# Renumbering the x_high/x_low slots so three features of the next batch half are split early, with matching changes to the schedule head and the GpSimd setup order

A Trainium2 kernel in raw Bass, reviewed for correctness before it was run.

## The reference

~~~python
import numpy as np
import jax
import jax.numpy as jnp
def _softmax(x, axis=-1):
    return jax.nn.softmax(x, axis=axis)
def _gelu(x):
    return jax.nn.gelu(x, approximate=True)
def _silu(x):
    return jax.nn.silu(x)
def _sigmoid(x):
    return jax.nn.sigmoid(x)
def _layernorm(x, axis=-1, eps=1e-05):
    m = jnp.mean(x, axis=axis, keepdims=True)
    v = jnp.var(x, axis=axis, keepdims=True)
    return (x - m) / jnp.sqrt(v + eps)
def _scatter_add(tgt, idx, src, axis=0):
    return tgt.at[idx].add(src)
def _segment_sum(src, seg, n):
    return jax.ops.segment_sum(src, seg, n)
kernel_name = 'mk_dlrm_tower_d1_rec_r8_e80de9'
def setup_inputs(seed: int=0):
    np.random.seed(seed)
    _w = jnp.asarray
    def _rec_inputs():
        import jax
        import jax.numpy as jnp
        _tk = jax.random.key(seed)
        dense_ctx = jax.random.normal(jax.random.fold_in(_tk, 190), (1024, 16), jnp.float32)
        ids = jnp.stack([jax.random.randint(jax.random.fold_in(_tk, 200 + f), (1024,), 0, v, jnp.int32) for f, v in enumerate([125000, 125000, 1000, 1000, 1250, 125000, 12500, 1250, 1250, 1000, 12500, 1250, 1250, 1000, 1000, 1000, 1250, 12500, 1000, 1250, 12500, 1000, 12500, 1000, 1250, 1000, 1000, 12500, 1000, 1250, 1000, 1000])], axis=1)
        tbl_0 = 0.05 * jax.random.normal(jax.random.fold_in(_tk, 500 + 0), (125000, 64), jnp.float32)
        tbl_1 = 0.05 * jax.random.normal(jax.random.fold_in(_tk, 500 + 1), (125000, 64), jnp.float32)
        tbl_2 = 0.05 * jax.random.normal(jax.random.fold_in(_tk, 500 + 2), (1000, 64), jnp.float32)
        tbl_3 = 0.05 * jax.random.normal(jax.random.fold_in(_tk, 500 + 3), (1000, 64), jnp.float32)
        tbl_4 = 0.05 * jax.random.normal(jax.random.fold_in(_tk, 500 + 4), (1250, 64), jnp.float32)
        tbl_5 = 0.05 * jax.random.normal(jax.random.fold_in(_tk, 500 + 5), (125000, 64), jnp.float32)
        tbl_6 = 0.05 * jax.random.normal(jax.random.fold_in(_tk, 500 + 6), (12500, 64), jnp.float32)
        tbl_7 = 0.05 * jax.random.normal(jax.random.fold_in(_tk, 500 + 7), (1250, 64), jnp.float32)
        tbl_8 = 0.05 * jax.random.normal(jax.random.fold_in(_tk, 500 + 8), (1250, 64), jnp.float32)
        tbl_9 = 0.05 * jax.random.normal(jax.random.fold_in(_tk, 500 + 9), (1000, 64), jnp.float32)
        tbl_10 = 0.05 * jax.random.normal(jax.random.fold_in(_tk, 500 + 10), (12500, 64), jnp.float32)
        tbl_11 = 0.05 * jax.random.normal(jax.random.fold_in(_tk, 500 + 11), (1250, 64), jnp.float32)
        tbl_12 = 0.05 * jax.random.normal(jax.random.fold_in(_tk, 500 + 12), (1250, 64), jnp.float32)
        tbl_13 = 0.05 * jax.random.normal(jax.random.fold_in(_tk, 500 + 13), (1000, 64), jnp.float32)
        tbl_14 = 0.05 * jax.random.normal(jax.random.fold_in(_tk, 500 + 14), (1000, 64), jnp.float32)
        tbl_15 = 0.05 * jax.random.normal(jax.random.fold_in(_tk, 500 + 15), (1000, 64), jnp.float32)
        tbl_16 = 0.05 * jax.random.normal(jax.random.fold_in(_tk, 500 + 16), (1250, 64), jnp.float32)
        tbl_17 = 0.05 * jax.random.normal(jax.random.fold_in(_tk, 500 + 17), (12500, 64), jnp.float32)
        tbl_18 = 0.05 * jax.random.normal(jax.random.fold_in(_tk, 500 + 18), (1000, 64), jnp.float32)
        tbl_19 = 0.05 * jax.random.normal(jax.random.fold_in(_tk, 500 + 19), (1250, 64), jnp.float32)
        tbl_20 = 0.05 * jax.random.normal(jax.random.fold_in(_tk, 500 + 20), (12500, 64), jnp.float32)
        tbl_21 = 0.05 * jax.random.normal(jax.random.fold_in(_tk, 500 + 21), (1000, 64), jnp.float32)
        tbl_22 = 0.05 * jax.random.normal(jax.random.fold_in(_tk, 500 + 22), (12500, 64), jnp.float32)
        tbl_23 = 0.05 * jax.random.normal(jax.random.fold_in(_tk, 500 + 23), (1000, 64), jnp.float32)
        tbl_24 = 0.05 * jax.random.normal(jax.random.fold_in(_tk, 500 + 24), (1250, 64), jnp.float32)
        tbl_25 = 0.05 * jax.random.normal(jax.random.fold_in(_tk, 500 + 25), (1000, 64), jnp.float32)
        tbl_26 = 0.05 * jax.random.normal(jax.random.fold_in(_tk, 500 + 26), (1000, 64), jnp.float32)
        tbl_27 = 0.05 * jax.random.normal(jax.random.fold_in(_tk, 500 + 27), (12500, 64), jnp.float32)
        tbl_28 = 0.05 * jax.random.normal(jax.random.fold_in(_tk, 500 + 28), (1000, 64), jnp.float32)
        tbl_29 = 0.05 * jax.random.normal(jax.random.fold_in(_tk, 500 + 29), (1250, 64), jnp.float32)
        tbl_30 = 0.05 * jax.random.normal(jax.random.fold_in(_tk, 500 + 30), (1000, 64), jnp.float32)
        tbl_31 = 0.05 * jax.random.normal(jax.random.fold_in(_tk, 500 + 31), (1000, 64), jnp.float32)
        _rk = jax.random.fold_in(_tk, 7)
        W_top1 = 0.0428746 * jax.random.normal(jax.random.fold_in(_tk, 801), (544, 512), jnp.float32)
        W_top2 = 0.0441942 * jax.random.normal(jax.random.fold_in(_tk, 802), (512, 256), jnp.float32)
        W_top3 = 0.0625 * jax.random.normal(jax.random.fold_in(_tk, 803), (256, 1), jnp.float32)
        b_top1 = jnp.zeros((512,), jnp.float32)
        b_top2 = jnp.zeros((256,), jnp.float32)
        return (dense_ctx, ids, tbl_0, tbl_1, tbl_2, tbl_3, tbl_4, tbl_5, tbl_6, tbl_7, tbl_8, tbl_9, tbl_10, tbl_11, tbl_12, tbl_13, tbl_14, tbl_15, tbl_16, tbl_17, tbl_18, tbl_19, tbl_20, tbl_21, tbl_22, tbl_23, tbl_24, tbl_25, tbl_26, tbl_27, tbl_28, tbl_29, tbl_30, tbl_31, W_top1, b_top1, W_top2, b_top2, W_top3)
    dense_ctx, ids, tbl_0, tbl_1, tbl_2, tbl_3, tbl_4, tbl_5, tbl_6, tbl_7, tbl_8, tbl_9, tbl_10, tbl_11, tbl_12, tbl_13, tbl_14, tbl_15, tbl_16, tbl_17, tbl_18, tbl_19, tbl_20, tbl_21, tbl_22, tbl_23, tbl_24, tbl_25, tbl_26, tbl_27, tbl_28, tbl_29, tbl_30, tbl_31, W_top1, b_top1, W_top2, b_top2, W_top3 = _rec_inputs()
    def _L0_rec_setup():
        import jax, jax.numpy as jnp
        import numpy as np
        B, F, D = (512, 32, 64)
        II, JJ = np.triu_indices(F, k=1)
        P = II.shape[0]
        key = jax.random.key(seed)
        kx, kk = jax.random.split(key)
        x = jax.random.normal(kx, (B, F, D), dtype=jnp.float32)
        kernels = jax.random.normal(kk, (P, D, D), dtype=jnp.float32) * 0.001
        return {'x': x, 'kernels': kernels}
    _L0_rec_all = _L0_rec_setup()
    _L0_rec_in = {k: v for k, v in _L0_rec_all.items() if k in ('kernels',)}
    del _L0_rec_all
    return {'dense_ctx': dense_ctx, 'ids': ids, 'tbl_0': tbl_0, 'tbl_1': tbl_1, 'tbl_2': tbl_2, 'tbl_3': tbl_3, 'tbl_4': tbl_4, 'tbl_5': tbl_5, 'tbl_6': tbl_6, 'tbl_7': tbl_7, 'tbl_8': tbl_8, 'tbl_9': tbl_9, 'tbl_10': tbl_10, 'tbl_11': tbl_11, 'tbl_12': tbl_12, 'tbl_13': tbl_13, 'tbl_14': tbl_14, 'tbl_15': tbl_15, 'tbl_16': tbl_16, 'tbl_17': tbl_17, 'tbl_18': tbl_18, 'tbl_19': tbl_19, 'tbl_20': tbl_20, 'tbl_21': tbl_21, 'tbl_22': tbl_22, 'tbl_23': tbl_23, 'tbl_24': tbl_24, 'tbl_25': tbl_25, 'tbl_26': tbl_26, 'tbl_27': tbl_27, 'tbl_28': tbl_28, 'tbl_29': tbl_29, 'tbl_30': tbl_30, 'tbl_31': tbl_31, 'W_top1': W_top1, 'b_top1': b_top1, 'W_top2': W_top2, 'b_top2': b_top2, 'W_top3': W_top3, 'L0_rec_kernels': _L0_rec_in['kernels']}
def reference(dense_ctx, ids, tbl_0, tbl_1, tbl_2, tbl_3, tbl_4, tbl_5, tbl_6, tbl_7, tbl_8, tbl_9, tbl_10, tbl_11, tbl_12, tbl_13, tbl_14, tbl_15, tbl_16, tbl_17, tbl_18, tbl_19, tbl_20, tbl_21, tbl_22, tbl_23, tbl_24, tbl_25, tbl_26, tbl_27, tbl_28, tbl_29, tbl_30, tbl_31, W_top1, b_top1, W_top2, b_top2, W_top3, L0_rec_kernels):
    import jax
    import jax.numpy as jnp
    def _L0_rec_ref(x, kernels):
        import jax, jax.numpy as jnp
        import numpy as np
        B, F, D = (512, 32, 64)
        II, JJ = np.triu_indices(F, k=1)
        P = II.shape[0]
        z = jnp.sum(x, axis=-1)
        xi = x[:, II, :]
        xj = x[:, JJ, :]
        outer = jnp.einsum('bpd,pde,bpe->bp', xi, kernels, xj)
        return jnp.concatenate([z, outer], axis=1)
    e = jnp.stack([tbl_0[ids[:, 0]], tbl_1[ids[:, 1]], tbl_2[ids[:, 2]], tbl_3[ids[:, 3]], tbl_4[ids[:, 4]], tbl_5[ids[:, 5]], tbl_6[ids[:, 6]], tbl_7[ids[:, 7]], tbl_8[ids[:, 8]], tbl_9[ids[:, 9]], tbl_10[ids[:, 10]], tbl_11[ids[:, 11]], tbl_12[ids[:, 12]], tbl_13[ids[:, 13]], tbl_14[ids[:, 14]], tbl_15[ids[:, 15]], tbl_16[ids[:, 16]], tbl_17[ids[:, 17]], tbl_18[ids[:, 18]], tbl_19[ids[:, 19]], tbl_20[ids[:, 20]], tbl_21[ids[:, 21]], tbl_22[ids[:, 22]], tbl_23[ids[:, 23]], tbl_24[ids[:, 24]], tbl_25[ids[:, 25]], tbl_26[ids[:, 26]], tbl_27[ids[:, 27]], tbl_28[ids[:, 28]], tbl_29[ids[:, 29]], tbl_30[ids[:, 30]], tbl_31[ids[:, 31]]], axis=1)
    z = _L0_rec_ref(e, L0_rec_kernels)
    z = z.reshape(z.shape[0], -1)
    h = jnp.concatenate([z, dense_ctx], axis=1)
    h = jnp.maximum(h @ W_top1 + b_top1, 0.0)
    h = jnp.maximum(h @ W_top2 + b_top2, 0.0)
    y = h @ W_top3
    return y
_drawn_inputs = setup_inputs
def setup_inputs(seed=0):
    import zlib
    import numpy as np
    out = dict(_drawn_inputs(seed))
    spreads = {'b_top1': (0.0, 0.1), 'b_top2': (0.0, 0.1)}
    factors = {'L0_rec_kernels': 64.0}
    for name, (base, spread) in spreads.items():
        noise = np.random.default_rng([zlib.crc32(name.encode()), seed]).standard_normal(out[name].shape)
        drawn = base * np.exp(spread * noise) if base else spread * noise
        out[name] = jnp.asarray(drawn.astype(out[name].dtype))
    for name, factor in factors.items():
        out[name] = (out[name] * factor).astype(out[name].dtype)
    return out
~~~

## The kernel before

This version passed the check below.

~~~python
import concourse.bass as bass
from concourse import mybir
from contextlib import ExitStack
PART = 128
B = 1024
F = 32
D = 64
NF = F // 2
DENSE = 16
H1, H2 = 512, 256
HB = 512
HALVES = B // HB
BT = HB // PART
GROUP = 4
ROWS = 32
PER_Z = GROUP * (ROWS // 2)
DENSE_ROW = 8
def tile_order():
    order = []
    for i in range(F - 2, -1, -1):
        ms = list(range((i + 1) // 2, NF))
        order += [(i, m) for m in (ms if i % 2 else ms[::-1])]
    return order
TILES = tile_order()
UNITS = len(TILES) // 2
for _u in range(UNITS):
    if TILES[2 * _u][1] > TILES[2 * _u + 1][1]:
        TILES[2 * _u], TILES[2 * _u + 1] = TILES[2 * _u + 1], TILES[2 * _u]
Z_TILES = len(TILES) // PER_Z + 1
K_COLS = len(TILES) * PART
K_CHUNK = 1024
K_HALF = K_CHUNK // 2
K_CHUNKS = K_COLS // K_CHUNK
TILES_A_CHUNK = K_CHUNK // PART
def z_row(t):
    g = t // GROUP
    return t // PER_Z, ROWS * (t % GROUP) + 2 * (g % (ROWS // 2))
def build(nc, ids, tables, kmat, dense_t, w1, b1, w2, b2, w3, out):
    fp32, fp32r, i32 = mybir.dt.float32, mybir.dt.float32r, mybir.dt.int32
    ALU, ACT = mybir.AluOpType, mybir.ActivationFunctionType
    T_SLOTS = 3
    P_SLOTS = 4
    X_SLOTS = 4
    XA_SLOTS = 4
    K_SLOTS = 3
    PAIR_ROWS = 2 * D
    K_AHEAD = 4
    N1, N2 = H1 // PART, H2 // PART
    z_dram = nc.dram_tensor("z_scratch", (Z_TILES, PART, B), fp32, kind="Internal").ap()
    with ExitStack() as ctx:
        def sb(name, shape, dt=fp32):
            return ctx.enter_context(nc.sbuf_tensor(name, shape, dt))
        def sem(name):
            return ctx.enter_context(nc.semaphore(name))
        k_split = sb("k_split", [PART, K_COLS], fp32r)
        x2 = sb("x2", [PART, NF, HB])
        k_raw = sb("k_raw", [PART, K_SLOTS, K_HALF])
        prod = sb("prod", [PART, P_SLOTS, 2 * HB])
        x_high = sb("x_high", [PART, XA_SLOTS, HB], fp32r)
        x_low = sb("x_low", [PART, XA_SLOTS, HB], fp32r)
        x_nat = sb("x_nat", [PART, X_SLOTS, BT, PAIR_ROWS])
        z_out = sb("z_out", [PART, HB])
        ids_all = sb("ids_all", [PART, HALVES * BT * F], i32)
        ids_now = sb("ids_now", [PART, BT * F], i32)
        ident = sb("ident", [PART, PART])
        SEL0 = ROWS - 2
        select = sb("select", [PART, SEL0 + ROWS])
        b1_sb = sb("b1_sb", [PART, N1])
        b2_sb = sb("b2_sb", [PART, N2])
        w3_sb = sb("w3_sb", [PART, N2])
        t_ps = ctx.enter_context(nc.psum_tensor("t_ps", [PART, T_SLOTS, 2 * HB], fp32))
        z_ps = ctx.enter_context(nc.psum_tensor("z_ps", [PART, HB], fp32))
        xt_ps = ctx.enter_context(nc.psum_tensor("xt_ps", [PART, HB], fp32))
        h1_sb = prod[:, :, :].rearrange("p s (t b) -> p (s t) b", b=HB)
        h2_sb = x2[:, 0:HALVES * N2, :]
        y_sb = x2[0:1, HALVES * N2:HALVES * N2 + HALVES, :]
        def parts(at, n):
            return k_split[:, at:at + n], k_split[:, at + n:at + 2 * n]
        at_z = 2 * Z_TILES * H1
        at_w2 = at_z + 2 * HALVES * Z_TILES * HB
        at_h1 = at_w2 + 2 * N1 * H2
        w1_parts = [parts(2 * k * H1, H1) for k in range(Z_TILES)]
        z_parts = [[parts(at_z + 2 * (hb * Z_TILES + k) * HB, HB) for k in range(Z_TILES)] for hb in range(HALVES)]
        w2_parts = parts(at_w2, N1 * H2)
        h1_parts = [parts(at_h1 + 2 * q * HB, HB) for q in range(HALVES * N1)]
        assert H1 == HB == K_HALF and N1 * H2 == 2 * K_HALF
        PARTS_FREE = at_h1 // (2 * PART)
        s_small = sem("small_loaded")
        s_kraw = [sem(f"k_raw_loaded{n}") for n in range(K_SLOTS)]
        s_khigh = sem("k_high_ready")
        s_klow = sem("k_low_ready")
        s_ksplit = sem("k_split_ready")
        s_const = sem("constants_ready")
        s_ids = sem("ids_now_ready")
        s_pairs = sem("pool_went_on")
        s_gather = [sem(f"gathered{n}") for n in range(X_SLOTS)]
        s_xt = sem("x_transposed")
        s_x2 = sem("x2_ready")
        s_xhigh = sem("x_high_ready")
        s_xlow = sem("x_low_ready")
        s_xsplit = sem("x_split_ready")
        s_t = sem("t_ready")
        s_prod = sem("prod_ready")
        s_sum = sem("sums_done")
        s_xsum = sem("x_sums_done")
        s_zout = sem("z_out_ready")
        s_zstore = sem("z_stored")
        s_zload = sem("z_loaded")
        s_high = sem("mlp_operands_high")
        s_low = sem("mlp_operands_low")
        s_h1high = sem("h1_high")
        s_h1low = sem("h1_low")
        s_layer = sem("layer_outputs_in_psum")
        s_act = sem("layer_outputs_in_sbuf")
        s_out = sem("out_stored")
        def count(h, per_half, n):
            return h * per_half + (per_half + n)
        GATHERED = 16 * 2 * BT
        ZSTORE_CREDIT = 16
        SUMS = len(TILES) // GROUP
        SUMS_A_Z = PER_Z // GROUP
        SPLITS = F - 1
        LAST_Z = Z_TILES - 1
        units_until = {i: max(n for n, (j, _) in enumerate(TILES) if j == i) // 2 + 1 for i in range(F - 1)}
        first_unit = {i: min(n for n, (j, _) in enumerate(TILES) if j == i) // 2 for i in range(F - 1)}
        SPLITS_AT, SPLITS_EVERY = 72, 4
        EARLY_AT = [first_unit[0] + 2, first_unit[0] + 5]
        plan = []
        prepared, chunks, across, splits, summed = F, 0, 0, 0, 0
        def prepare_feature():
            nonlocal prepared, chunks, across
            while chunks < min(K_CHUNKS, K_AHEAD + F - prepared):
                while across < chunks - 1:
                    plan.append(("K across", across))
                    across += 1
                plan.append(("K", chunks))
                chunks += 1
            prepared -= 1
            if prepared % 2:
                plan.append(("pair", prepared // 2))
            if prepared < F - 1:
                plan.append(("split", prepared))
        for u in range(UNITS):
            i_now = min(TILES[2 * u][0], TILES[2 * u + 1][0])
            while prepared > i_now:
                prepare_feature()
            while across < chunks and 2 * u + 1 >= across * TILES_A_CHUNK:
                plan.append(("K across", across))
                across += 1
            plan.append(("unit", u))
            while across < chunks:
                plan.append(("K across", across))
                across += 1
            while prepared > max(0, i_now - (XA_SLOTS - 1)):
                prepare_feature()
            if u % 2 == 1 and u >= 3:
                plan.append(("sum", summed))
                summed += 1
            if u == first_unit[0]:
                plan.append(("embedding sums", 0))
            if u >= SPLITS_AT and (u - SPLITS_AT) % SPLITS_EVERY == 0 and splits < 2 * Z_TILES + 2:
                plan.append(("mlp split", splits))
                splits += 1
            if u in EARLY_AT:
                plan.append(("early", EARLY_AT.index(u)))
            if u - 1 in EARLY_AT:
                plan.append(("early low", EARLY_AT.index(u - 1)))
        while summed < SUMS:
            plan.append(("sum", summed))
            summed += 1
        head = plan[:plan.index(("unit", 0))]
        plan = plan[len(head):]
        early = [[("pair", NF - 1), ("split", F - 2)], [("pair", NF - 2), ("split", F - 3)]]
        assert [x for x in head if x[0] in ("pair", "split")] == early[0] + early[1]
        z_order = []
        for what, n in plan:
            if what == "sum" and n % SUMS_A_Z == SUMS_A_Z - 1:
                z_order.append(n // SUMS_A_Z)
            elif what == "embedding sums":
                z_order.append(LAST_Z)
        z_slot = {zt: NF - 1 - n for n, zt in enumerate(z_order[:-1])}
        def k_columns(c):
            at = c * K_CHUNK
            return slice(at, at + K_HALF), slice(at + K_HALF, at + K_CHUNK)
        def own_rows(i):
            return (slice(0, D), slice(D, PART)) if i % 2 == 0 else (slice(D, PART), slice(0, D))
        def x2_free(m):
            return max(u for u in range(UNITS) if m in (TILES[2 * u][1], TILES[2 * u + 1][1])) + 1
        SPLIT = [x for zt in z_order for x in (("w1", 0, zt), ("z", 0, zt))] + [("w2", 0, 0), ("w2", 0, 1)]
        STAGED = len(SPLIT)
        SPLIT += [("z", 1, zt) for zt in z_order]
        def staged_count(n):
            slot = n % K_SLOTS
            items = [SPLIT[k] for k in range(slot, n + 1, K_SLOTS)]
            return 16 * len(range(slot, K_CHUNKS, K_SLOTS)) + sum(48 if x == ("z", 0, LAST_Z) else 16 for x in items)
        def split_operands(n):
            kind, hb, k = SPLIT[n]
            if n < STAGED:
                source = k_raw[:, n % K_SLOTS, :]
            else:
                source = x2[:, z_slot[k], :] if k in z_slot else z_out[:, :]
            if kind == "w2":
                return source, [part[:, k * K_HALF:k * K_HALF + K_HALF] for part in w2_parts]
            return source, (w1_parts[k] if kind == "w1" else z_parts[hb][k])
        LAYERS = [(1, hb, n) for hb in range(HALVES) for n in range(N1)]
        LAYERS += [(2, hb, n) for hb in range(HALVES) for n in range(N2)]
        LAYERS += [(3, hb, 0) for hb in range(HALVES)]
        BANKS = 2 * T_SLOTS + 2
        def bank(q):
            q = q % BANKS
            return t_ps[:, q // 2, q % 2 * HB:q % 2 * HB + HB] if q < 2 * T_SLOTS else (z_ps, xt_ps)[q % 2][:, :]
        block = ctx.enter_context(nc.Block())
        @block.sync
        def _(sp):
            sp.dma_start(ids_all[:, :], ids).then_inc(s_small, 16)
            sp.dma_start(b1_sb[:, :], b1).then_inc(s_small, 16)
            sp.dma_start(b2_sb[:, :], b2).then_inc(s_small, 16)
            sp.dma_start(w3_sb[:, :], w3).then_inc(s_zstore, 16)
            def load_k(chunk, slot):
                sp.dma_start(k_raw[:, slot, :], chunk).then_inc(s_kraw[slot], 16)
            for slot in range(K_SLOTS):
                load_k(kmat[slot], slot)
            rounds, left = K_CHUNKS // K_SLOTS, K_CHUNKS % K_SLOTS
            with sp.Fori(1, rounds) as r:
                for slot in range(K_SLOTS):
                    sp.wait_ge(s_ksplit, r * (2 * K_SLOTS) + 2 * (slot + 1 - K_SLOTS))
                    load_k(kmat[bass.ds(r * K_SLOTS + slot, 1)].rearrange("c p n -> (c p) n"), slot)
            for slot in range(left):
                sp.wait_ge(s_ksplit, 2 * ((rounds - 1) * K_SLOTS + slot + 1))
                load_k(kmat[rounds * K_SLOTS + slot], slot)
            def load_z(hb, zt, dst, loaded):
                sp.wait_ge(s_zstore, 16 * (hb * Z_TILES + z_order.index(zt) + 1) + ZSTORE_CREDIT)
                src = z_dram[zt][:, hb * HB:hb * HB + HB]
                if zt < LAST_Z:
                    sp.dma_start(dst, src).then_inc(loaded, 16)
                else:
                    lo, hi = DENSE_ROW, DENSE_ROW + DENSE
                    sp.dma_start(dst[0:lo], src[0:lo, :]).then_inc(loaded, 16)
                    sp.dma_start(dst[lo:hi], dense_t[:, hb * HB:hb * HB + HB]).then_inc(loaded, 16)
                    sp.dma_start(dst[hi:PART], src[hi:PART, :]).then_inc(loaded, 16)
            sp.wait_ge(s_ksplit, 2 * K_CHUNKS)
            for n, (kind, hb, k) in enumerate(SPLIT[:STAGED]):
                slot = n % K_SLOTS
                if n >= K_SLOTS:
                    sp.wait_ge(s_low, n - K_SLOTS + 1)
                if kind == "z":
                    load_z(hb, k, k_raw[:, slot, :], s_kraw[slot])
                else:
                    src = w1[:, k] if kind == "w1" else w2[:, k]
                    sp.dma_start(k_raw[:, slot, :], src).then_inc(s_kraw[slot], 16)
            sp.wait_ge(s_xsum, count(HALVES, 1, 0))
            for zt in z_order[:-1]:
                sp.wait_ge(s_prod, count(HALVES - 1, UNITS, x2_free(z_slot[zt])))
                load_z(1, zt, x2[:, z_slot[zt], :], s_zload)
            sp.wait_ge(s_act, len(LAYERS))
            sp.dma_start(out, y_sb).then_inc(s_out, 16)
            sp.wait_ge(s_out, 16)
        @block.gpsimd
        def _(pool):
            nc.gpsimd.memset(ident[:, :], 0.0).then_inc(s_const, 1)
            nc.gpsimd.memset(select[:, :], 0.0).then_inc(s_const, 1)
            pool.wait_ge(s_small, 48)
            nc.gpsimd.tensor_copy(ids_now[:, :], ids_all[:, 0:BT * F]).then_inc(s_ids, 1)
            pool.wait_ge(s_const, 2)
            nc.gpsimd.affine_select(out=ident[:, :], in_=ident[:, :], compare_op=ALU.not_equal, fill=1.0,
                                    base=0, pattern=[[-1, PART]], channel_multiplier=1).then_inc(s_const, 1)
            pool.wait_ge(s_const, 3)
            nc.gpsimd.memset(select[0:D, SEL0:SEL0 + 1], 1.0).then_inc(s_const, 1)
            pool.wait_ge(s_const, 4)
            nc.gpsimd.memset(select[D:PART, SEL0 + 1:SEL0 + 2], 1.0).then_inc(s_const, 1)
            pool.sem_inc(s_xt, NF)
            pool.sem_inc(s_x2, NF)
            pool.sem_inc(s_t, UNITS)
            pool.sem_inc(s_prod, UNITS)
            pool.sem_inc(s_sum, SUMS)
            pool.sem_inc(s_xsum, 1)
            pool.sem_inc(s_zout, Z_TILES)
            with pool.Fori(0, HALVES) as h:
                pool.wait_ge(s_ids, h + 1)
                pool.sem_inc(s_pairs, 1)
                for n in range(NF):
                    m, slot = NF - 1 - n, n % X_SLOTS
                    pool.wait_ge(s_xt, count(h, NF, n + 1 - X_SLOTS))
                    pool.sem_inc(s_pairs, 1)
                    for r in (1, 0):
                        f = 2 * m + r
                        for bt in range(BT):
                            nc.gpsimd.indirect_dma_start(
                                x_nat[:, slot, bt, D * r:D * r + D], None, tables[f],
                                bass.IndirectOffsetOnAxis(ap=ids_now[:, bt * F + f:bt * F + f + 1], axis=0),
                            ).then_inc(s_gather[slot], 16)
                for slot in range(X_SLOTS):
                    pool.wait_ge(s_gather[slot], (h + 1) * (GATHERED * NF // X_SLOTS))
                    pool.sem_inc(s_pairs, 1)
                nc.gpsimd.tensor_copy(ids_now[:, :], ids_all[:, bass.ds((HALVES - 1 - h) * (BT * F), BT * F)])\
                    .then_inc(s_ids, 1)
        @block.scalar
        def _(act):
            def pair(h, m):
                act.wait_ge(s_xt, count(h, NF, NF - m))
                act.wait_ge(s_prod, count(h, UNITS, x2_free(m) - UNITS))
                if m == NF - 1:
                    act.wait_ge(s_xsum, count(h, 1, 0))
                nc.scalar.copy(x2[:, m, :], xt_ps[:, :]).then_inc(s_x2, 1)
            def high_part(h, i):
                own, other = own_rows(i)
                act.wait_ge(s_x2, count(h, NF, NF - i // 2))
                before = i + XA_SLOTS
                if before < F - 1:
                    act.wait_ge(s_t, count(h, UNITS, units_until[before]))
                else:
                    act.wait_ge(s_t, count(h, UNITS, units_until[i % XA_SLOTS] - UNITS))
                nc.scalar.copy(x_high[own, i % XA_SLOTS, :], x2[own, i // 2, :]).then_inc(s_xhigh, 1)
                nc.scalar.copy(x_high[other, i % XA_SLOTS, :], x2[own, i // 2, :])
            def low_part_across(h, i):
                own, other = own_rows(i)
                act.wait_ge(s_xlow, h * SPLITS + (F - 1 - i))
                nc.scalar.copy(x_low[other, i % XA_SLOTS, :], x_low[own, i % XA_SLOTS, :]).then_inc(s_xsplit, 1)
            def k_high(c):
                first, _ = k_columns(c)
                act.wait_ge(s_kraw[c % K_SLOTS], 16 * (c // K_SLOTS + 1))
                nc.scalar.copy(k_split[:, first], k_raw[:, c % K_SLOTS, :]).then_inc(s_khigh, 1)
            def k_across(c):
                first, second = k_columns(c)
                act.wait_ge(s_klow, c + 1)
                nc.scalar.copy(k_split[D:PART, first], k_split[0:D, second]).then_inc(s_ksplit, 1)
                act.wait_ge(s_ksplit, 2 * c + 1)
                nc.scalar.copy(k_split[0:D, second], k_raw[D:PART, c % K_SLOTS, :]).then_inc(s_ksplit, 1)
            def mlp_high(n):
                if n == 0:
                    act.wait_ge(s_t, count(HALVES - 1, UNITS, PARTS_FREE))
                if n < STAGED:
                    act.wait_ge(s_kraw[n % K_SLOTS], staged_count(n))
                elif n == STAGED:
                    act.wait_ge(s_zload, 16 * (Z_TILES - 1 + 2))
                elif n == len(SPLIT) - 1:
                    act.wait_ge(s_zout, count(HALVES, Z_TILES, 0))
                source, (high, _) = split_operands(n)
                nc.scalar.copy(high, source).then_inc(s_high, 1)
            for what, k in head:
                if what == "K":
                    k_high(k)
                elif what == "K across":
                    k_across(k)
                elif what == "pair":
                    pair(0, k)
                else:
                    high_part(0, k)
                    low_part_across(0, k)
            with act.Fori(0, HALVES) as h:
                def z_tile(n, src):
                    act.wait_ge(s_zstore, h * (16 * Z_TILES) + (16 * n + ZSTORE_CREDIT))
                    nc.scalar.copy(z_out[:, :], src[:, :]).then_inc(s_zout, 1)
                    act.wait_ge(s_zout, count(h, Z_TILES, n + 1))
                    act.dma_start(z_dram[z_order[n]][:, bass.ds(h * HB, HB)], z_out[:, :]).then_inc(s_zstore, 16)
                n = 0
                waiting = []
                for what, k in plan:
                    if waiting and (what in ("split", "sum") or what == "unit" and k >= first_unit[waiting[0]]):
                        low_part_across(h, waiting.pop(0))
                    if what in ("K", "K across"):
                        with act.If(h < 1):
                            k_high(k) if what == "K" else k_across(k)
                    elif what == "pair":
                        pair(h, k)
                    elif what == "split":
                        high_part(h, k)
                        waiting.append(k)
                    elif what == "mlp split":
                        with act.If(h > HALVES - 2):
                            mlp_high(k)
                    elif what == "early":
                        with act.If(h < HALVES - 1):
                            (_, m), (_, i) = early[k]
                            pair(h + 1, m)
                            high_part(h + 1, i)
                    elif what == "early low":
                        with act.If(h < HALVES - 1):
                            low_part_across(h + 1, early[k][1][1])
                    elif what == "sum" and k % SUMS_A_Z == SUMS_A_Z - 1:
                        act.wait_ge(s_sum, count(h, SUMS, k + 1))
                        z_tile(n, z_ps)
                        n += 1
                    elif what == "embedding sums":
                        act.wait_ge(s_xsum, count(h, 1, 1))
                        z_tile(n, xt_ps)
                        n += 1
            act.wait_ge(s_t, count(HALVES, UNITS, 0))
            for n in range(STAGED, len(SPLIT)):
                mlp_high(n)
            for q in range(HALVES * N1):
                act.wait_ge(s_act, q + 1)
                nc.scalar.copy(h1_parts[q][0], h1_sb[:, q, :]).then_inc(s_h1high, 1)
            act.wait_ge(s_zstore, 16 * HALVES * Z_TILES + ZSTORE_CREDIT)
        @block.vector
        def _(dve):
            def low_part(h, i):
                own, _ = own_rows(i)
                dve.wait_ge(s_xhigh, h * SPLITS + (F - 1 - i))
                nc.vector.tensor_tensor(x_low[own, i % XA_SLOTS, :], x2[own, i // 2, :],
                                        x_high[own, i % XA_SLOTS, :].bitcast(fp32), ALU.subtract).then_inc(s_xlow, 1)
            def k_low(c):
                first, second = k_columns(c)
                dve.wait_ge(s_khigh, c + 1)
                nc.vector.tensor_tensor(k_split[:, second], k_raw[:, c % K_SLOTS, :],
                                        k_split[:, first].bitcast(fp32), ALU.subtract).then_inc(s_klow, 1)
            def mlp_low(n):
                source, (high, low) = split_operands(n)
                dve.wait_ge(s_high, n + 1)
                nc.vector.tensor_tensor(low, source, high.bitcast(fp32), ALU.subtract).then_inc(s_low, 1)
            for what, k in head:
                if what == "K":
                    k_low(k)
                elif what == "split":
                    low_part(0, k)
            with dve.Fori(0, HALVES) as h:
                waiting = []
                for what, k in plan:
                    if what in ("K", "split", "sum") and waiting:
                        low_part(h, waiting.pop(0))
                    if what == "K":
                        with dve.If(h < 1):
                            k_low(k)
                    if what == "split":
                        waiting.append(k)
                    if what == "mlp split":
                        with dve.If(h > HALVES - 2):
                            mlp_low(k)
                    if what == "early low":
                        with dve.If(h < HALVES - 1):
                            low_part(h + 1, early[k][1][1])
                    if what != "unit":
                        continue
                    (ia, ma), (ib, mb) = TILES[2 * k], TILES[2 * k + 1]
                    if waiting and waiting[0] >= min(ia, ib):
                        low_part(h, waiting.pop(0))
                    dve.wait_ge(s_t, count(h, UNITS, k + 1))
                    if k == first_unit[min(ia, ib)]:
                        dve.wait_ge(s_x2, count(h, NF, NF - min(ia, ib) // 2))
                    if k % 2 == 0:
                        dve.wait_ge(s_sum, count(h, SUMS, k // 2 + 1 - P_SLOTS // 2))
                    if ma == mb:
                        xj = x2[:, ma:ma + 1, :].broadcast_to([PART, 2, HB])
                    else:
                        xj = x2[:, ma:mb + 1, :]
                    view = lambda t: t.rearrange("p (t b) -> p t b", b=HB)
                    nc.vector.tensor_tensor(view(prod[:, k % P_SLOTS, :]), view(t_ps[:, k % T_SLOTS, :]), xj,
                                            ALU.mult).then_inc(s_prod, 1)
                    if waiting:
                        low_part(h, waiting.pop(0))
            for n in range(STAGED, len(SPLIT)):
                mlp_low(n)
            def h1_low_part(q):
                high, low = h1_parts[q]
                dve.wait_ge(s_h1high, q + 1)
                nc.vector.tensor_tensor(low, h1_sb[:, q, :], high.bitcast(fp32), ALU.subtract).then_inc(s_h1low, 1)
            dve.wait_ge(s_small, 48)
            dve.wait_ge(s_sum, count(HALVES, SUMS, 0))
            dve.wait_ge(s_prod, count(HALVES, UNITS, 0))
            for q, (layer, hb, n) in enumerate(LAYERS):
                dve.wait_ge(s_layer, q + 1)
                if layer == 3:
                    nc.vector.tensor_copy(y_sb[0:1, hb, :], bank(q)[0:1, :]).then_inc(s_act, 1)
                else:
                    bias, dst = (b1_sb, h1_sb[:, q, :]) if layer == 1 else (b2_sb, h2_sb[:, hb * N2 + n, :])
                    nc.vector.tensor_scalar(dst, bank(q), bias[:, n:n + 1], 0.0, ALU.add, ALU.max).then_inc(s_act, 1)
                if 1 <= q <= HALVES * N1:
                    h1_low_part(q - 1)
        @block.tensor
        def _(pe):
            pe.wait_ge(s_const, 5)
            def pair(h, m):
                n, slot = NF - 1 - m, (NF - 1 - m) % X_SLOTS
                pe.wait_ge(s_gather[slot], h * (GATHERED * NF // X_SLOTS) + GATHERED * (n // X_SLOTS + 1))
                if n == 0:
                    pe.wait_ge(s_zout, count(h, Z_TILES, z_order.index(LAST_Z) + 1 - Z_TILES))
                pe.wait_ge(s_x2, count(h, NF, n))
                for bt in range(BT):
                    last = nc.tensor.transpose(xt_ps[:, bt * PART:bt * PART + PART], x_nat[:, slot, bt, :], ident[:, :])
                last.then_inc(s_xt, 1)
            for what, k in head:
                if what == "pair":
                    pair(0, k)
            with pe.Fori(0, HALVES) as h:
                def unit(u):
                    pe.wait_ge(s_prod, count(h, UNITS, max(u + 1 - T_SLOTS, 0)))
                    for t in (2 * u, 2 * u + 1):
                        i, m = TILES[t]
                        if u == first_unit[i]:
                            pe.wait_ge(s_xsplit, h * SPLITS + (F - 1 - i))
                        if t % TILES_A_CHUNK == 0:
                            pe.wait_ge(s_ksplit, 2 * (t // TILES_A_CHUNK + 1))
                        dst = t_ps[:, u % T_SLOTS, t % 2 * HB:t % 2 * HB + HB]
                        weights = k_split[:, t * PART:t * PART + PART]
                        nc.tensor.matmul(dst, weights, x_high[:, i % XA_SLOTS, :], start=True, stop=False)
                        last = nc.tensor.matmul(dst, weights, x_low[:, i % XA_SLOTS, :], start=False, stop=True)
                    last.then_inc(s_t, 1)
                def selector(k):
                    return select[:, SEL0 - 2 * k:SEL0 - 2 * k + ROWS]
                def sum_round(g):
                    pe.wait_ge(s_prod, count(h, UNITS, 2 * g + 2))
                    k = g % SUMS_A_Z
                    if g == 0:
                        pe.wait_ge(s_zout, count(h, Z_TILES, 0))
                    elif k == 0:
                        pe.wait_ge(s_zout, count(h, Z_TILES, z_order.index(g // SUMS_A_Z - 1) + 1))
                    for c in range(GROUP):
                        u = 2 * g + c // 2
                        last = nc.tensor.matmul(z_ps[ROWS * c:ROWS * c + ROWS, :], selector(k),
                                                prod[:, u % P_SLOTS, c % 2 * HB:c % 2 * HB + HB],
                                                start=(k == 0), stop=(k == SUMS_A_Z - 1))
                    last.then_inc(s_sum, 1)
                def embedding_sums():
                    pe.wait_ge(s_x2, count(h, NF, NF))
                    for m in range(NF):
                        k, c = m // GROUP, m % GROUP
                        last = nc.tensor.matmul(xt_ps[ROWS * c:ROWS * c + ROWS, :], selector(k), x2[:, m, :],
                                                start=(k == 0), stop=(k == NF // GROUP - 1))
                    last.then_inc(s_xsum, 1)
                for what, k in plan:
                    if what == "pair":
                        pair(h, k)
                    elif what == "unit":
                        unit(k)
                    elif what == "sum":
                        sum_round(k)
                    elif what == "embedding sums":
                        embedding_sums()
                    elif what == "early":
                        with pe.If(h < HALVES - 1):
                            pair(h + 1, early[k][0][1])
            def product(dst, w, x, cols, first, last_one):
                (wh, wl), (xh, xl) = w, x
                nc.tensor.matmul(dst, wh[:, cols], xh, start=first, stop=False)
                nc.tensor.matmul(dst, wl[:, cols], xh, start=False, stop=False)
                return nc.tensor.matmul(dst, wh[:, cols], xl, start=False, stop=last_one)
            pe.wait_ge(s_prod, count(HALVES, UNITS, 0))
            for hb in range(HALVES):
                if hb > 0:
                    pe.wait_ge(s_zout, count(HALVES, Z_TILES, 0))
                for k in z_order:
                    pe.wait_ge(s_low, SPLIT.index(("z", hb, k)) + 1)
                    for n in range(N1):
                        last = product(bank(hb * N1 + n), w1_parts[k], z_parts[hb][k],
                                       slice(n * PART, n * PART + PART), k == z_order[0], k == z_order[-1])
                        if k == z_order[-1]:
                            last.then_inc(s_layer, 1)
            for hb in range(HALVES):
                for n in range(N2):
                    q = LAYERS.index((2, hb, n))
                    pe.wait_ge(s_act, q - BANKS + 1)
                    for k in range(N1):
                        pe.wait_ge(s_h1low, hb * N1 + k + 1)
                        last = product(bank(q), w2_parts, h1_parts[hb * N1 + k],
                                       slice(k * H2 + n * PART, k * H2 + n * PART + PART), k == 0, k == N1 - 1)
                    last.then_inc(s_layer, 1)
            for hb in range(HALVES):
                q = LAYERS.index((3, hb, 0))
                pe.wait_ge(s_act, LAYERS.index((2, hb, N2 - 1)) + 1)
                for k in range(N2):
                    last = nc.tensor.matmul(bank(q)[0:1, :], w3_sb[:, k:k + 1], h2_sb[:, hb * N2 + k, :],
                                            start=(k == 0), stop=(k == N2 - 1))
                last.then_inc(s_layer, 1)
def kernel(**inputs):
    import numpy as np
    import concourse.bacc as bacc
    from concourse.bass_utils import run_bass_kernel_spmd
    given = {k: np.asarray(v) for k, v in inputs.items()}
    pair = {}
    for i in range(F):
        for j in range(i + 1, F):
            pair[i, j] = len(pair)
    kernels = given["L0_rec_kernels"]
    kmat = np.zeros((len(TILES), D, 2, D), kernels.dtype)
    w_top1 = given["W_top1"]
    w1 = np.zeros((Z_TILES, PART, H1), w_top1.dtype)
    for t, (i, m) in enumerate(TILES):
        zt, row = z_row(t)
        for r in range(2):
            if 2 * m + r > i:
                p = pair[i, 2 * m + r]
                kmat[t, :, r] = kernels[p]
                w1[zt, row + r] = w_top1[F + p]
    for f in range(F):
        m = f // 2
        w1[-1, ROWS * (m % GROUP) + 2 * (m // GROUP) + f % 2] = w_top1[f]
    w1[-1, DENSE_ROW:DENSE_ROW + DENSE] = w_top1[F + len(pair):]
    kmat = kmat.reshape(K_CHUNKS, 2, TILES_A_CHUNK // 2, D, PART).transpose(0, 1, 3, 2, 4).reshape(K_CHUNKS, PART, K_HALF)
    arrays = {
        "ids": given["ids"].reshape(HALVES * BT, PART, F).transpose(1, 0, 2).reshape(PART, -1),
        "kmat": kmat,
        "dense_t": given["dense_ctx"].T,
        "w1": w1.transpose(1, 0, 2),
        "b1": given["b_top1"].reshape(-1, PART).T,
        "w2": given["W_top2"].reshape(-1, PART, H2).transpose(1, 0, 2).reshape(PART, 2, -1),
        "b2": given["b_top2"].reshape(-1, PART).T,
        "w3": given["W_top3"].reshape(-1, PART).T,
        **{f"tbl_{f}": given[f"tbl_{f}"] for f in range(F)},
    }
    arrays = {f"in_{k}": np.ascontiguousarray(v) for k, v in arrays.items()}
    nc = bacc.Bacc("TRN2", target_bir_lowering=False, num_devices=1, dynamic_dma_scratch_size=4096)
    aps = {k[3:]: nc.dram_tensor(k, a.shape, mybir.dt.from_np(a.dtype), kind="ExternalInput").ap()
           for k, a in arrays.items()}
    out = nc.dram_tensor("out_y", (1, B), mybir.dt.float32, kind="ExternalOutput").ap()
    tables = [aps.pop(f"tbl_{f}") for f in range(F)]
    build(nc, tables=tables, out=out, **aps)
    result = run_bass_kernel_spmd(nc, [arrays], core_ids=[0])
    return result.results[0]["out_y"].reshape(B, 1)
~~~

## The change

The change shortens the start of each batch half by having features 30, 29 and 28 already split when the half begins, where before only 30 and 29 were. An explicit table `XA_SLOT` replaces `i % XA_SLOTS` and places feature 0 in feature 3's slot, so the slots of features 2, 1 and 4 come free before the half ends. The early steps move to units 121, 123 and 125, and feature 0 is split only once feature 3's units are finished. On GpSimd the constants and semaphore credits are issued before the wait for the ids, so setup no longer sits behind that DMA.

~~~diff
--- before.py
+++ after.py
@@ -122,10 +122,12 @@
         SPLITS = F - 1
         LAST_Z = Z_TILES - 1
         units_until = {i: max(n for n, (j, _) in enumerate(TILES) if j == i) // 2 + 1 for i in range(F - 1)}
         first_unit = {i: min(n for n, (j, _) in enumerate(TILES) if j == i) // 2 for i in range(F - 1)}
+        XA_SLOT = {i: (F - 2 - i) % XA_SLOTS for i in range(1, F - 1)}
+        XA_SLOT[0] = XA_SLOT[3]
         SPLITS_AT, SPLITS_EVERY = 72, 4
-        EARLY_AT = [first_unit[0] + 2, first_unit[0] + 5]
+        EARLY_AT = [first_unit[0] + n for n in (1, 3, 5)]
         plan = []
         prepared, chunks, across, splits, summed = F, 0, 0, 0, 0
         def prepare_feature():
             nonlocal prepared, chunks, across
@@ -141,18 +143,18 @@
             if prepared < F - 1:
                 plan.append(("split", prepared))
         for u in range(UNITS):
             i_now = min(TILES[2 * u][0], TILES[2 * u + 1][0])
-            while prepared > i_now:
+            while prepared > (i_now if u > 0 else F - XA_SLOTS):
                 prepare_feature()
             while across < chunks and 2 * u + 1 >= across * TILES_A_CHUNK:
                 plan.append(("K across", across))
                 across += 1
             plan.append(("unit", u))
             while across < chunks:
                 plan.append(("K across", across))
                 across += 1
-            while prepared > max(0, i_now - (XA_SLOTS - 1)):
+            while prepared > max(0 if i_now < 3 else 1, i_now - (XA_SLOTS - 1)):
                 prepare_feature()
             if u % 2 == 1 and u >= 3:
                 plan.append(("sum", summed))
                 summed += 1
@@ -169,10 +171,10 @@
             plan.append(("sum", summed))
             summed += 1
         head = plan[:plan.index(("unit", 0))]
         plan = plan[len(head):]
-        early = [[("pair", NF - 1), ("split", F - 2)], [("pair", NF - 2), ("split", F - 3)]]
-        assert [x for x in head if x[0] in ("pair", "split")] == early[0] + early[1]
+        early = [[("pair", NF - 1), ("split", F - 2)], [("pair", NF - 2), ("split", F - 3)], [("split", F - 4)]]
+        assert [x for x in head if x[0] in ("pair", "split")] == sum(early, [])
         z_order = []
         for what, n in plan:
             if what == "sum" and n % SUMS_A_Z == SUMS_A_Z - 1:
                 z_order.append(n // SUMS_A_Z)
@@ -258,10 +260,8 @@
         @block.gpsimd
         def _(pool):
             nc.gpsimd.memset(ident[:, :], 0.0).then_inc(s_const, 1)
             nc.gpsimd.memset(select[:, :], 0.0).then_inc(s_const, 1)
-            pool.wait_ge(s_small, 48)
-            nc.gpsimd.tensor_copy(ids_now[:, :], ids_all[:, 0:BT * F]).then_inc(s_ids, 1)
             pool.wait_ge(s_const, 2)
             nc.gpsimd.affine_select(out=ident[:, :], in_=ident[:, :], compare_op=ALU.not_equal, fill=1.0,
                                     base=0, pattern=[[-1, PART]], channel_multiplier=1).then_inc(s_const, 1)
             pool.wait_ge(s_const, 3)
@@ -274,8 +274,11 @@
             pool.sem_inc(s_prod, UNITS)
             pool.sem_inc(s_sum, SUMS)
             pool.sem_inc(s_xsum, 1)
             pool.sem_inc(s_zout, Z_TILES)
+            pool.wait_ge(s_const, 5)
+            pool.wait_ge(s_small, 48)
+            nc.gpsimd.tensor_copy(ids_now[:, :], ids_all[:, 0:BT * F]).then_inc(s_ids, 1)
             with pool.Fori(0, HALVES) as h:
                 pool.wait_ge(s_ids, h + 1)
                 pool.sem_inc(s_pairs, 1)
                 for n in range(NF):
@@ -304,19 +307,20 @@
                 nc.scalar.copy(x2[:, m, :], xt_ps[:, :]).then_inc(s_x2, 1)
             def high_part(h, i):
                 own, other = own_rows(i)
                 act.wait_ge(s_x2, count(h, NF, NF - i // 2))
-                before = i + XA_SLOTS
-                if before < F - 1:
+                before = min((j for j in range(i + 1, F - 1) if XA_SLOT[j] == XA_SLOT[i]), default=None)
+                if before is not None:
                     act.wait_ge(s_t, count(h, UNITS, units_until[before]))
                 else:
-                    act.wait_ge(s_t, count(h, UNITS, units_until[i % XA_SLOTS] - UNITS))
-                nc.scalar.copy(x_high[own, i % XA_SLOTS, :], x2[own, i // 2, :]).then_inc(s_xhigh, 1)
-                nc.scalar.copy(x_high[other, i % XA_SLOTS, :], x2[own, i // 2, :])
+                    last = min(j for j in range(F - 1) if XA_SLOT[j] == XA_SLOT[i])
+                    act.wait_ge(s_t, count(h, UNITS, units_until[last] - UNITS))
+                nc.scalar.copy(x_high[own, XA_SLOT[i], :], x2[own, i // 2, :]).then_inc(s_xhigh, 1)
+                nc.scalar.copy(x_high[other, XA_SLOT[i], :], x2[own, i // 2, :])
             def low_part_across(h, i):
                 own, other = own_rows(i)
                 act.wait_ge(s_xlow, h * SPLITS + (F - 1 - i))
-                nc.scalar.copy(x_low[other, i % XA_SLOTS, :], x_low[own, i % XA_SLOTS, :]).then_inc(s_xsplit, 1)
+                nc.scalar.copy(x_low[other, XA_SLOT[i], :], x_low[own, XA_SLOT[i], :]).then_inc(s_xsplit, 1)
             def k_high(c):
                 first, _ = k_columns(c)
                 act.wait_ge(s_kraw[c % K_SLOTS], 16 * (c // K_SLOTS + 1))
                 nc.scalar.copy(k_split[:, first], k_raw[:, c % K_SLOTS, :]).then_inc(s_khigh, 1)
@@ -370,14 +374,13 @@
                         with act.If(h > HALVES - 2):
                             mlp_high(k)
                     elif what == "early":
                         with act.If(h < HALVES - 1):
-                            (_, m), (_, i) = early[k]
-                            pair(h + 1, m)
-                            high_part(h + 1, i)
+                            for step, x in early[k]:
+                                pair(h + 1, x) if step == "pair" else high_part(h + 1, x)
                     elif what == "early low":
                         with act.If(h < HALVES - 1):
-                            low_part_across(h + 1, early[k][1][1])
+                            low_part_across(h + 1, early[k][-1][1])
                     elif what == "sum" and k % SUMS_A_Z == SUMS_A_Z - 1:
                         act.wait_ge(s_sum, count(h, SUMS, k + 1))
                         z_tile(n, z_ps)
                         n += 1
@@ -396,10 +399,10 @@
         def _(dve):
             def low_part(h, i):
                 own, _ = own_rows(i)
                 dve.wait_ge(s_xhigh, h * SPLITS + (F - 1 - i))
-                nc.vector.tensor_tensor(x_low[own, i % XA_SLOTS, :], x2[own, i // 2, :],
-                                        x_high[own, i % XA_SLOTS, :].bitcast(fp32), ALU.subtract).then_inc(s_xlow, 1)
+                nc.vector.tensor_tensor(x_low[own, XA_SLOT[i], :], x2[own, i // 2, :],
+                                        x_high[own, XA_SLOT[i], :].bitcast(fp32), ALU.subtract).then_inc(s_xlow, 1)
             def k_low(c):
                 first, second = k_columns(c)
                 dve.wait_ge(s_khigh, c + 1)
                 nc.vector.tensor_tensor(k_split[:, second], k_raw[:, c % K_SLOTS, :],
@@ -427,9 +430,9 @@
                         with dve.If(h > HALVES - 2):
                             mlp_low(k)
                     if what == "early low":
                         with dve.If(h < HALVES - 1):
-                            low_part(h + 1, early[k][1][1])
+                            low_part(h + 1, early[k][-1][1])
                     if what != "unit":
                         continue
                     (ia, ma), (ib, mb) = TILES[2 * k], TILES[2 * k + 1]
                     if waiting and waiting[0] >= min(ia, ib):
@@ -491,10 +494,10 @@
                         if t % TILES_A_CHUNK == 0:
                             pe.wait_ge(s_ksplit, 2 * (t // TILES_A_CHUNK + 1))
                         dst = t_ps[:, u % T_SLOTS, t % 2 * HB:t % 2 * HB + HB]
                         weights = k_split[:, t * PART:t * PART + PART]
-                        nc.tensor.matmul(dst, weights, x_high[:, i % XA_SLOTS, :], start=True, stop=False)
-                        last = nc.tensor.matmul(dst, weights, x_low[:, i % XA_SLOTS, :], start=False, stop=True)
+                        nc.tensor.matmul(dst, weights, x_high[:, XA_SLOT[i], :], start=True, stop=False)
+                        last = nc.tensor.matmul(dst, weights, x_low[:, XA_SLOT[i], :], start=False, stop=True)
                     last.then_inc(s_t, 1)
                 def selector(k):
                     return select[:, SEL0 - 2 * k:SEL0 - 2 * k + ROWS]
                 def sum_round(g):
@@ -526,10 +529,11 @@
                         sum_round(k)
                     elif what == "embedding sums":
                         embedding_sums()
                     elif what == "early":
-                        with pe.If(h < HALVES - 1):
-                            pair(h + 1, early[k][0][1])
+                        if early[k][0][0] == "pair":
+                            with pe.If(h < HALVES - 1):
+                                pair(h + 1, early[k][0][1])
             def product(dst, w, x, cols, first, last_one):
                 (wh, wl), (xh, xl) = w, x
                 nc.tensor.matmul(dst, wh[:, cols], xh, start=first, stop=False)
                 nc.tensor.matmul(dst, wl[:, cols], xh, start=False, stop=False)
~~~

## The check

The check is the build for the chip, then a run in the instruction-level simulator with its race detector on. The run must end, and the outputs must be finite and agree with the reference within bounds. The ways it can end:

A. it passes
B. a data race: two accesses to the same memory (SBUF, PSUM or DRAM) that nothing orders, a PSUM bank conflict among them
C. a semaphore race: a wait that different increments can meet, or an increment or clear that is not ordered with a wait and can change what the wait sees
D. deadlock or hang: instructions wait on each other for ever, whether the build finds the cycle, the simulator stops, or the run times out
E. NaN or inf turns up in an output or on the way
F. wrong values: finite, but they differ from the reference by more than the check allows
G. a read of memory that was never written or still holds another tile's data, or an access out of bounds
H. the build refuses the kernel: no space, an operand or instruction that the hardware rules do not allow, or a check of the builder such as low-precision accumulation
I. the chip stops the program with an error

## The review, before the run

The schedule has 256 tiles and 128 units. Relevant values:
- `first_unit`: 4→91, 3→98, 2→105, 1→112, 0→120.
- `units_until`: 5→91, 4→98, 3→105, 2→113, 1→120, 0→128.

**Slot reuse (most at risk).** `XA_SLOT` gives slot 0 to 30, 26, …, 2; slot 1 to 29, …, 1; slot 2 to 28, …, 4; and slot 3 to 27, …, 3, 0.
- Inside a half, `before` is i+4, except for feature 0, where it is 3.
- Feature 0 is prepared only when `i_now < 3`, after unit 105. It waits for 105 units, which covers feature 3's last unit, 104.
- Features 30, 29 and 28 of the next half wait for 113, 120 and 98 units. Those are the ends of the last users 2, 1 and 4.
- Feature 27 waits for all 128 units, the end of feature 0.
- In the head the same waits are met by `pool.sem_inc(s_t, UNITS)`.

**Parity flip in slot 3.** Feature 3 owns rows 64–127 and feature 0 owns rows 0–63, so the writers of `x_low` swap rows.
- DVE now writes rows that ACT wrote for feature 3.
- The chain is ACT `s_xsplit` → PE units → `s_t` ≥ 105 waited by ACT → `s_xhigh` → DVE, which is closed.
- DVE's old read of `x_high` is closed by ACT's `s_xlow` wait in `low_part_across`.
- Feature 27 of the next half flips back under the 128-unit wait.

**Split counts.** The head does 30, 29, 28. The loop plan does 27…0. The early steps do three for h=1. That is 31 per half, always in descending order, so `h * SPLITS + (F - 1 - i)` matches on all three split semaphores. `waiting` is empty before the early steps, because feature 0's low part is popped at the sum in step 105.

**Head.** Preparing down to `F - XA_SLOTS` = 28 gives pair 15, split 30, pair 14, split 29, split 28. This equals `sum(early, [])`. K6 moves into the head after K across 4, and its raw slot needs only across 3. No wait there depends on the loop.

**Early steps, deadlock.**
- PE's pair 15 follows unit 121 and sum 59. It needs the embedding-sum `s_zout`, which ACT issues at step 120.
- ACT's pair 15 needs `s_xsum` and 121 products. DVE unit 120 needs sum 58, which PE has already issued.
- DVE's early low parts follow units 122, 124 and 126. These need sums 59, 60 and 61, each issued by PE before the unit in question.
- PE's pair 14 needs `s_x2` from ACT's pair 15, which comes earlier in ACT's order.
- Entry 2 holds no pair. PE skips it through `early[k][0][0] == "pair"`, while ACT runs `high_part` and DVE takes `early[k][-1][1]` = 28. The last step, 126, lies inside the plan.

**x2 and xt_ps.** `x2_free(15)` and `x2_free(14)` are both 121. Unit 121 reads only slots 12 and 13, so the overwrite at step 121 is guarded by `s_prod` and `s_xsum`. The transposes wait for the `z_out` copy of `xt_ps`. `z_order` stays [0, 1, 2, 4, 3].

**GpSimd.** `ids_now` is still copied after `s_small` ≥ 48, and gathers still wait on `s_ids`. The credits still precede every gather, and so every other engine's increments of those semaphores. `s_const` is incremented by GpSimd alone, five times.

**Unchanged.** DVE operands still start on the same rows. MLP staging, PSUM banks and the high/low arithmetic are untouched.

The place that deserves least trust is slot 3's handover from 3 to 0 to 27, because rows change writer there. The waits cover it.

A 91%, B 3%, C 1%, D 3%, E 0.5%, F 1%, G 0.3%, H 0.2%, I 0%.

Forecast: A

## The result

The version passed the check.

## An earlier try

An earlier version of this change failed with a data race:

~~~text
RaceCondition: Serialization hazard (Pool instruction with Q7 core 0 writing SBUF partitions 64-79 then Pool instruction with Q7 core 4 writing SBUF partitions 64-79): the earlier instruction is Pool instruction #10 and engine Pool is only synchronized with Pool instructions through #9 when the current instruction issues; two Q7 cores both reading, or both writing, the same 16 SBUF partitions at the same time can corrupt data and hang the Pool engine (seen on trn2 hardware). Make the Pool engine wait for the earlier instruction's completion before it issues the current one.
Earlier instruction:
I-158 :  PL Memset wait:S[constants_ready]>=4 out=[dt.float32@select_set+3999:[[62, 64], [1, 1]]] mode=Const constant=1065353216  update:S[constants_ready]++1
Current instruction:
I-167 :  PL TensorCopy wait:S[small_loaded]>=48 out=[dt.int32@ids_now_set:[[128, 128], [1, 128]]] in=[dt.int32@ids_all_set:[[256, 128], [1, 128]]]  update:S[ids_now_ready]++1
~~~

From that version to this one:

~~~diff
--- before.py
+++ after.py
@@ -275,6 +275,7 @@
             pool.sem_inc(s_sum, SUMS)
             pool.sem_inc(s_xsum, 1)
             pool.sem_inc(s_zout, Z_TILES)
+            pool.wait_ge(s_const, 5)
             pool.wait_ge(s_small, 48)
             nc.gpsimd.tensor_copy(ids_now[:, :], ids_all[:, 0:BT * F]).then_inc(s_ids, 1)
             with pool.Fori(0, HALVES) as h:
~~~

## Which parts matter

Each of these was run through the same check:

- the change without its part at lines 262 to 278 (from `pool.wait_ge(s_small, 48)`) of the kernel before: passed the check
- the change without its part at lines 308 to 318 (from `before = i + XA_SLOTS`) of the kernel before: read memory that it had not written, or went out of bounds ("RuntimeError: Attempt to read data for sbuf tensor x_high (id: 10) accessed memory that's uninitialized")
- the change without its part at lines 431 to 531 (from `low_part(h + 1, early[k][1][1])`) of the kernel before: was refused by the build ("IndexError: list index out of range /   line 609, in kernel: build(nc, tables=tables, out=out, **aps) /   line 398, in build: @block.vector")

## Why

**Slot reuse.** `XA_SLOT` must be the only slot numbering in use, and every reuse must wait for the slot's last reader.
- Slot 0 ends with feature 2, slot 1 with feature 1, slot 2 with feature 4. Slot 3 passes from 3 to 0.
- `high_part` now derives both cases from the table: `before = min((j for j in range(i + 1, F - 1) if XA_SLOT[j] == XA_SLOT[i]), default=None)` inside a half, and `units_until[last] - UNITS` across halves.
- Features 30, 29 and 28 of the next half thus wait for 113, 120 and 98 units. Feature 27 waits for all 128.

The left-out run decides the consistency part. With ACT still on the old numbering, feature 30 is written to slot 30 % 4 = 2 while `low_part` reads slot 0. That run stopped on a read of uninitialised `x_high`.

**Feature 0 behind feature 3.** Feature 3 uses units 98 to 104, so feature 0's high part waits for 105 units. `max(0 if i_now < 3 else 1, i_now - (XA_SLOTS - 1))` places split 0 after unit 105, when that wait looks only backwards.

With the old bound, split 0 would sit right after unit 98 (not run). In code order:
1. ACT reaches split 0 there and waits for 105 units.
2. DVE multiplies unit 99 and then enters `low_part` for feature 0, which waits on `s_xhigh` from that ACT step. It has 100 products.
3. PE's unit 103 needs 101 products, so units 103 and 104 never finish.

ACT waits for PE, PE for DVE and DVE for ACT: a deadlock.

**Rows swap owner in slot 3.** Feature 3 owns rows 64–127, feature 0 rows 0–63. PE's reads of feature 3 end before ACT's wait on `s_t` is met. ACT then raises `s_xhigh`, and only then may DVE overwrite `x_low`. ACT writes the other rows only after `s_xlow`.

**Three early splits.** The head prepares down to 28, and the assert ties it to `sum(early, [])`. Half 1 does not run the head, so the steps at units 121, 123 and 125 must supply the same three splits. With 28 features left in the plan, each half has 31, and `h * SPLITS + (F - 1 - i)` stays exact. The third entry holds only a split. `early[k][1][1]` on it gave the IndexError of the third left-out run; `early[k][-1][1]` and PE's test of `early[k][0][0]` handle it.

**GpSimd order.** The last constant is `memset(select[D:PART, ...])`, starting at partition 64. By the race message, its core 0 writes partitions 64–79, which core 4 writes in the full-width `tensor_copy` to `ids_now`. The buffers differ, yet the two must be ordered. The earlier try put the copy straight after that memset and raced. `pool.wait_ge(s_const, 5)` waits for the memset's completion, and that version passes. The move itself is not needed for the result: the change without it also passed.

**Not settled.** The two left-out runs that failed show that the parts must agree, not that each new wait is needed. Feature 27's 128-unit wait looks redundant: ACT's last `z_tile` of a half already waits for all sums, which need all products. No run removes a single `s_t` wait. No timing is shown, so the gain at the start of a half is unproven.

## On a chip

No chip run or timing is shown, so whether the earlier splits save time is open. On the Pool hazard, the tool message says such overlap of cores was seen on trn2 hardware to corrupt data and hang the engine, and the Trainium skill's "GPSIMD Engine Reference" says consecutive Pool instructions are no barrier between cores; `pool.wait_ge(s_const, 5)` answers both.

## The review in hindsight

The forecast was right. What decided it was the slot table worked out with real numbers: last users 2, 1, 4 and 0 of the four slots, matched to waits of 113, 120, 98 and 128 units, and feature 0 placed after unit 105. Following the row swap from 3 to 0 through `s_t`, `s_xhigh` and `s_xlow` closed the least familiar place.

There is one real gap, in the GpSimd paragraph. It says "`s_const` is incremented by GpSimd alone, five times" and checks the data path of `ids_now`. It never says what the added `pool.wait_ge(s_const, 5)` orders. The copy now comes right after a memset that starts at partition 64, and by the race message two Pool instructions in which different Q7 cores write the same 16 partitions need a completion wait between them, even with no shared buffer. The earlier try failed for want of exactly that line. The paragraph as written would have cleared that version too.

## What to carry to other kernels

When Pool instructions are moved, compare their start partitions with those of the earlier Pool instructions not yet waited for, even if they touch different tensors: different Q7 cores both reading, or both writing, the same 16 partitions need a completion wait or an explicit drain between them. When a slot formula becomes a table, every engine that indexes the buffer must move with it; here leaving out one engine's part gave a read of unwritten memory. When a list gains an entry of another shape, check every fixed index into it on every engine.
